# A change to a kernel

A Trainium2 kernel in raw Bass. Each change is traced through the code before it is run; then its result is given, and at the end why.

## The inputs

From the reference program:

~~~python
kernel_name = 'mk_adaln_d1_jaxref_r2_f5b9ad'
~~~

The reference program's inputs, by name, type and shape:

~~~text
L0_attn_x: float32 [2, 4096, 512]
L0_attn_win_f: float32 [2048, 512]
L0_attn_wconv_f: float32 [1024, 1, 4]
L0_attn_bconv_f: float32 [1024]
L0_attn_wx_f: float32 [64, 1024]
L0_attn_wdt_f: float32 [1024, 32]
L0_attn_bdt_f: float32 [1024]
L0_attn_Alog_f: float32 [1024, 16]
L0_attn_Dp_f: float32 [1024]
L0_attn_wout_f: float32 [512, 1024]
L0_attn_win_b: float32 [2048, 512]
L0_attn_wconv_b: float32 [1024, 1, 4]
L0_attn_bconv_b: float32 [1024]
L0_attn_wx_b: float32 [64, 1024]
L0_attn_wdt_b: float32 [1024, 32]
L0_attn_bdt_b: float32 [1024]
L0_attn_Alog_b: float32 [1024, 16]
L0_attn_Dp_b: float32 [1024]
L0_attn_wout_b: float32 [512, 1024]
L0_attn_wproj: float32 [512, 1024]
L0_attn_bproj: float32 [512]
L0_ffn_weight: float32 [512, 512]
L0_ffn_bias: float32 [512]
L0_c: float32 [2, 512]
L0_wmod: float32 [512, 3072]
~~~

## The kernel

This version passes the check below. Parts that the changes do not touch are left out, as marked.

~~~python
import concourse.bass as bass
from concourse import mybir
from contextlib import ExitStack
ACT = mybir.ActivationFunctionType
ALU = mybir.AluOpType
AX = mybir.AxisListType
EXP_LN = "natural_log_exp_and_others"
SILU = "silu_and_others"
f32 = mybir.dt.float32
u32 = mybir.dt.uint32
f8 = mybir.dt.float8e4
P = 128
D = 512
DI = 1024
N = 16
TAPS = 4
RANK = 32
# ... lines 18 to 20 left out
T = 512
TT = T // P
KD = D // P
MT = DI // P
NQ = N // 2
POS = MT * NQ
CH_DIR = ROWS // T
CHUNKS = 2 * CH_DIR
CH_SEQ = L // T
HALO = TAPS - 1
W_U = T + HALO
BLK = 32
NBLK = D // BLK
# ... lines 34 to 41 left out
NS, NA, NT = len(STRAIGHT), len(ASIDE), len(TURNED)
PLACES = 4
JOINS = {n: min(n // 2 + LATE, NQ - 1) for n in ASIDE}
HC, HR = 4, NA
KEPT_BEHIND = 4
AHEAD = 6
GROUP = 32
NG = P // GROUP
# ... lines 50 to 68 left out
BANK = {name: bank for name, at, bank in SCHEDULE}
BY_END = [name for name, at, bank in sorted(SCHEDULE, key=lambda entry: entry[1][-1])]
NUM = {name: e for e, name in enumerate(BY_END)}
LAST = {}
for e, (name, at, bank) in enumerate(SCHEDULE):
    earlier = [other for other, _, b in SCHEDULE[:e] if b == bank]
    LAST[name] = (earlier[-1], False) if earlier else ([other for other, _, b in SCHEDULE if b == bank][-1], True)
URGENT = [f"Z{j}" for j in range(MT)] + ["U3"]
# ... lines 77 to 79 left out
BY_ACT = [name for name in sorted(AT, key=lambda name: (TAKE[name], name not in URGENT, NUM[name])) if name[0] != "Y"]
EVA = len(BY_ACT)
NUM_ACT = {name: e for e, name in enumerate(BY_ACT)}
GATED = {7: (("Z", 0),), 15: (("Z", 1),), 23: (("Z", 2),), 31: (("C", 0), ("Z", 3)), 39: (("C", 2), ("Z", 4)),
         47: (("C", 4), ("Z", 5)), 53: (("C", 6), ("Z", 6)), 63: (("Z", 7),)}
# ... lines 85 to 92 stand in the diff
RING = 2
NORM_POS = 54
C_SCALE, C_SHIFT, C_KEEP, C_ROWS = 0, KD, 2 * KD, 2 * KD + 1
MODC = C_ROWS + 2 * TT
XR, XS = ROWS // P, ROWS // P // 2
def setup_stage(nc, io, dram):
    with ExitStack() as ctx:
        sb = lambda name, shape, dt=f32: ctx.enter_context(nc.sbuf_tensor(name, shape, dt))
        sem = lambda name: ctx.enter_context(nc.semaphore(name))
        ident = sb("su_ident", [P, P])
# ... lines 103 to 105 left out
        stack = sb("su_stack", [P, GROUP])
        taps, wtap = sb("su_taps", [P, 2, MT * NG]), sb("su_wtap", [P, 2, MT * NG, GROUP])
# ... lines 108 to 113 left out
        modt = sb("su_modt", [P, CHUNKS + 2, MODC])
# ... lines 115 to 120 left out
        loaded, wout_loaded = sem("su_loaded"), [sem("su_wout_loaded0"), sem("su_wout_loaded1")]
# ... lines 122 to 127 left out
        x_loaded, flip_made = [sem(f"su_x_loaded{k}") for k in range(8)], sem("su_flip_made")
# ... lines 129 to 171 left out
        def _(pool):
            pool.memset(ident[:], 0.0).then_inc(ident_made, 1)
            pool.wait_ge(ident_made, 1)
            pool.affine_select(out=ident[:], in_=ident[:], compare_op=ALU.not_equal, fill=1.0, base=0,
                               pattern=[[-1, P]], channel_multiplier=1).then_inc(ident_made, 1)
# ... lines 177 to 179 left out
            pool.affine_select(out=flip[:], in_=flip[:], compare_op=ALU.not_equal, fill=1.0, base=1 - P,
                               pattern=[[1, P]], channel_multiplier=1).then_inc(flip_made, 1)
            pool.memset(stack[:], 0.0).then_inc(stack_made, 1)
            for k in range(TAPS):
                pool.wait_ge(stack_made, k + 1)
                pool.affine_select(out=stack[:], in_=stack[:], compare_op=ALU.not_equal, fill=1.0, base=-k * GROUP,
                                   pattern=[[-1, GROUP]], channel_multiplier=1).then_inc(stack_made, 1)
# ... lines 187 to 241 left out
        def _(dve):
# ... lines 243 to 299 left out
            for lo, n in ((0, CH_DIR), (CHUNKS, 2)):
                nc.vector.tensor_scalar(modt[:, lo:lo + n, C_ROWS:C_ROWS + TT], by_chunk(rstd[:])[:, 0:n], -1.0, None, ALU.mult)
                ins = nc.vector.tensor_tensor(modt[:, lo:lo + n, C_ROWS + TT:MODC], by_chunk(rstd[:])[:, 0:n], mean[:, 0:n],
                                              ALU.mult)
            ins.then_inc(rows_kept, 1)
def scan_stage(nc, io, dram):
    with ExitStack() as ctx:
        sb = lambda name, shape, dt=f32: ctx.enter_context(nc.sbuf_tensor(name, shape, dt))
        ps = lambda name, shape: ctx.enter_context(nc.psum_tensor(name, shape, f32))
        sem = lambda name: ctx.enter_context(nc.semaphore(name))
        ident = sb("ident", [P, P])
        win_u, wtap = sb("win_u", [P, RING, KD, P]), sb("wtap", [P, RING, NG, GROUP])
        win_z, skip = sb("win_z", [P, 2, KD, P]), sb("skip", [P, 2, P])
        wx, wdt, comb = sb("wx", [P, MT, RANK + 2 * N]), sb("wdt", [RANK, DI]), sb("comb", [P, MT, D])
# ... lines 314 to 319 stand in the diff
        hT = sb("hT", [P, 2, KD, T])
        u = sb("u", [P, 2, MT, T])
        z = sb("z", [P, T])
        dbc = sb("dbc", [P, T])
# ... lines 324 to 327 left out
        hC, hR, turned = sb("hC", [P, HC, T]), sb("hR", [P, HR, T]), sb("turned", [P, NT, T])
        CT = sb("CT", [P, 2, TT, N])
# ... lines 330 to 334 left out
        bg = [ps("bg0", [P, T]), ps("bg1", [P, T]), ps("bg2", [P, T])]
        consts_made, cleared = sem("consts_made"), sem("cleared")
        x_loaded, wx_loaded, wdt_loaded = sem("x_loaded"), sem("wx_loaded"), sem("wdt_loaded")
        comb_loaded = [sem("comb_loaded0"), sem("comb_loaded1")]
        bconv_loaded, modt_loaded = sem("bconv_loaded"), sem("modt_loaded")
        A_loaded = [sem("A_loaded0"), sem("A_loaded1")]
        wu_loaded, wt_loaded = ([sem(f"wu_loaded{k}") for k in range(RING)], [sem(f"wt_loaded{k}") for k in range(RING)])
        pre_stored, hist_stored, tapped_loaded = ([sem("pre_stored0"), sem("pre_stored1")], sem("hist_stored"),
                                                  sem("tapped_loaded"))
# ... lines 344 to 347 left out
        bg_ready, bg_free = sem("bg_ready"), sem("bg_free")
        cur_loaded, hist_made = sem("cur_loaded"), sem("hist_made")
        u_made, z_made = sem("u_made"), sem("z_made")
        dl_exp, dl_ln, delta_made, du_made = sem("dl_exp"), sem("dl_ln"), sem("delta_made"), sem("du_made")
        dA_made, dBu_made, h_made = sem("dA_made"), sem("dBu_made"), sem("h_made")
# ... lines 353 to 359 stand in the diff
        freed = lambda i, name: i * EVA + (PRO + NUM_ACT[name] + 1)
        straight = lambda g, n: g * NS + (len([k for k in STRAIGHT if k < n]) + C0)
        aside = lambda g, n: g * NA + len([k for k in ASIDE if k < n])
        side = lambda g, n: g * len(SIDE) + len([k for k in SIDE if k < n])
        ring = lambda g, q: (g * NQ + q) % AHEAD
        KEEPING = [q for q in range(NQ) if 2 * q in STRAIGHT or 2 * q + 1 in STRAIGHT]
        kept = lambda g, q: g * len(KEEPING) + len([k for k in KEEPING if k < q])
# ... lines 367 to 375 stand in the diff
                sp.dma_start(wtap[:, m % RING].rearrange("p j c -> p (j c)"),
# ... lines 377 to 386 stand in the diff
                sp.dma_start(comb[:, half * TT:(half + 1) * TT, :],
                             dram["comb"][d][:, half * TT * D:(half + 1) * TT * D]).then_inc(comb_loaded[half], 16)
            def load_z(d, j):
                sp.dma_start(win_z[:, j % 2].rearrange("p k c -> p (k c)"), io["win"][d, MT + j]).then_inc(wz_loaded[j % 2], 16)
                sp.dma_start(skip[:, j % 2], dram["skip"][d, j]).then_inc(sk_loaded[j % 2], 16)
            def load_steps(d):
                sp.dma_start(wdt[:], io["wdtT"][d]).then_inc(wdt_loaded, 16)
                sp.dma_start(bdt[:], io["bdt"][:, d, :]).then_inc(wdt_loaded, 16)
            def load_BC(s, stored, last, turned, d):
                sp.dma_start(dram["bc"][s], dbc[RANK:RANK + 2 * N, :]).then_inc(dbc_stored, 16)
# ... lines 397 to 414 left out
            def chunk(i, s, rows, row0, d, d1, d2):
                for p in range(POS):
# ... lines 417 to 430 left out
                    if p % NQ == 1 and j > 0:
                        sp.wait_ge(bg_ready, ready(i, f"Y{j - 1}"))
                        load_z(d if j < MT - 1 else d1, (j + 1) % MT)
                    for tt in range(TT):
                        if p == TAKE[f"O{tt}"]:
                            sp.wait_ge(bg_free, freed(i, f"O{tt}"))
                            sp.dma_start(dram["part"][bass.ds(i * KD + tt, 1)].rearrange("a p t -> p (a t)"),
                                         outev[:, tt % 2, :]).then_inc(out_stored[tt % 2], 16)
                    if p == TAKE["O0"]:
                        sp.dma_start(cur[:], dram["modt"][:, 2:, :][:, bass.ds(i, 1), :].rearrange("p a c -> p (a c)")).then_inc(cur_loaded, 16)
                    for m in range(MT):
                        if p == AT[f"C{m}"][-1] + 1:
# ... lines 443 to 449 stand in the diff
                        if p == AT[f"U{m}"][-1] + 1 and m + RING < MT:
                            sp.wait_ge(bg_ready, ready(i, f"U{m}"))
                            load_wu(d1, m + RING)
                        if p == TAKE[f"U{m}"]:
# ... lines 454 to 462 stand in the diff
                        store_hist(s)
                    if p == TAKE["C7"] + 1:
                        sp.wait_ge(bg_free, freed(i, "C7"))
                        sp.dma_start(bconv[:], io["bconv"][:, d2, :]).then_inc(bconv_loaded, 16)
                    if p == TAKE["D7"] + 1:
                        sp.wait_ge(bg_free, freed(i, "D7"))
                        load_steps(d1)
                    if p == AT["X"][-1] + 1:
                        sp.wait_ge(bg_ready, ready(i, "X"))
                        sp.dma_start(wx[:], io["wx"][d2]).then_inc(wx_loaded, 16)
                    if p == POS - 1:
                        sp.wait_ge(bg_free, freed(i, "X"))
# ... lines 475 to 528 stand in the diff
                    chunk(q * 2 + s, s, "x", q * (2 * T) + (2 + s) * T, 0, 0, 0)
            chunk(CH_DIR - 2, 0, "x_reversed", 0, 0, 0, 1)
            chunk(CH_DIR - 1, 1, "x_reversed", T, 0, 1, 1)
            with sp.Fori(0, half) as q:
                for s in range(2):
                    chunk(q * 2 + (CH_DIR + s), s, "x_reversed", q * (2 * T) + (2 + s) * T, 1, 1, 1)
            for s in range(2):
                chunk(CHUNKS - 2 + s, s, "x", 0, 1, 1, 1)
            for tt in range(TT):
                sp.wait_ge(bg_free, EVA * CHUNKS + PRO + tt + 1)
                sp.dma_start(dram["part"][CHUNKS * KD + tt], outev[:, tt % 2, :]).then_inc(out_stored[tt % 2], 16)
            for k in range(2):
                sp.wait_ge(out_stored[k], 32 * (CHUNKS + 1) + O0)
            sp.wait_ge(x_loaded, 16 * TT * (CHUNKS + 2))
            for q in range(NQ):
# ... lines 544 to 573 stand in the diff
            pool.memset(z[:], 0.0).then_inc(consts_made, 1)
            for started, count in ((h_made, H0), (hC_made, C0), (hC_used, U0), (hR_used, R0), (state_saved, S0),
                                   (z_made, Z0), (hist_made, 1), (dA_made, DU0)):
                pool.sem_inc(started, count)
            def steps(g, m, s, made):
                pool.wait_ge(dl_ln, g + 1)
                pool.tensor_tensor(delta[:, m % 2, :], sp_a[:], sp_r[:], ALU.add).then_inc(delta_made, 1)
                pool.wait_ge(delta_made, g + 1)
                if m == 0:
                    pool.wait_ge(u_made, made)
                pool.tensor_tensor(du[:, m % 2, :], delta[:, m % 2, :], u[:, s, m, :], ALU.mult).then_inc(du_made, 1)
            steps(0, 0, 0, MT)
            for i in range(CHUNKS):
                s = i % 2
                for j in range(MT):
                    g = i * MT + j
                    pool.wait_ge(du_made, g + 1)
                    for q in range(NQ):
                        p = j * NQ + q
                        pool.wait_ge(h_made, g * N + 2 * (q + 1 - AHEAD) + H0)
                        before, pair = divmod(g * NQ + q - AHEAD, NQ)
# ... lines 595 to 614 left out
                        if q == 6:
                            m, ms = (j + 1, s) if j + 1 < MT else (0, 1 - s)
# ... lines 617 to 620 left out
        def _(act):
            def take_step(made, bank, g, m):
                act.wait_ge(bg_ready, made)
                if g > 0:
                    act.wait_ge(delta_made, g)
                act.activation(sp_r[:], bank[:], ACT.Relu, bias=bdt[:, m:m + 1])
                act.activation(sp_a[:], bank[:], ACT.Abs, bias=bdt[:, m:m + 1]).then_inc(bg_free, 1)
            def step_exp(taken):
                act.wait_ge(bg_free, taken)
                act.activation(sp_a[:], sp_a[:], ACT.Exp, scale=-1.0).then_inc(dl_exp, 1)
            def step_ln(g):
                act.wait_ge(dl_exp, g + 1)
                act.activation(sp_a[:], sp_a[:], ACT.Ln, bias=1.0).then_inc(dl_ln, 1)
            def take_hT(made, bank, k, slot, table):
                act.wait_ge(bg_ready, made)
                act.activation(hT[:, slot, k, :], bank[:], ACT.Identity, scale=table[:, C_SCALE + k:C_SCALE + k + 1],
# ... lines 637 to 647 stand in the diff
                act.wait_ge(bg_ready, made)
                act.activation(u[:, s, m, :], bank[:], ACT.Identity, bias=bconv[:, m:m + 1]).then_inc(bg_free, 1)
            def silu_u(taken, m, count, s):
                act.wait_ge(bg_free, taken)
                both = u[:, s, m:m + count, :].rearrange("p m t -> p (m t)")
                act.activation(both, both, ACT.Silu).then_inc(u_made, count)
            def take_z(made, bank, g):
                act.wait_ge(bg_ready, made)
                act.wait_ge(gated, g + 1)
                act.copy(z[:], bank[:]).then_inc(bg_free, 1)
            def silu_z(taken):
                act.wait_ge(bg_free, taken)
                act.activation(z[:], z[:], ACT.Silu).then_inc(z_made, 1)
            def take_dbc(made, bank):
                act.wait_ge(bg_ready, made)
                act.copy(dbc[0:RANK + 2 * N, :], bank[0:RANK + 2 * N, :]).then_inc(bg_free, 1)
            def take_CT(made, bank, slot):
                act.wait_ge(bg_ready, made)
                rows = bank[:].rearrange("p (t n) -> p t n", t=TT)
                act.copy(CT[:, slot], rows[:, :, RANK + N:RANK + 2 * N]).then_inc(bg_free, 1)
            def take_turned(made, bank, n, s):
                act.wait_ge(bg_ready, made)
                for tt in range(TT):
                    ins = act.mul(turned[:, TURNED.index(n), tt * P:(tt + 1) * P], bank[:, tt * P:(tt + 1) * P],
                                  CT[:, s, tt, n:n + 1])
                ins.then_inc(bg_free, 1)
# ... lines 674 to 691 stand in the diff
                if before in STRAIGHT:
                    act.wait_ge(hC_made, straight(tile, before + 1))
                    if before % 2 == 0 and before + 1 in STRAIGHT:
                        act.wait_ge(state_saved, kept(tile, before // 2 + 1) + S0)
                else:
                    act.wait_ge(h_made, tile * N + before + 1 + H0)
                act.activation(place(n)[:], delta[:, j % 2, :], ACT.Exp,
                               scale=A[:, i % 2, j * N + n:j * N + n + 1]).then_inc(dA_made, 1)
            def keep_state(g, j, n):
                if n in SIDE:
                    act.wait_ge(h_made, g * N + n + 1 + H0)
                    act.copy(state[:, j * N + n:j * N + n + 1], dBu[:, ring(g, n // 2), n % 2, T - 1:T]).then_inc(side_saved, 1)
            def take(name, i, s, g):
                kind, k, made, bank = name[0], int(name[1:] or 0), ready(i, name), bg[BANK[name]]
                if kind == "D":
                    if k == 0:
                        act.wait_ge(wdt_loaded, i * 32 + 64)
                    take_step(made, bank, g + 1, k)
                if kind == "O":
                    if k == 0:
# ... lines 712 to 721 stand in the diff
                    take_dbc(made, bank)
                if kind == "T":
                    take_turned(made, bank, k % N, s)
                if kind == "K":
                    take_CT(made, bank, 1 - s)
                if kind == "H":
# ... lines 728 to 766 stand in the diff
                act.wait_ge(bg_free, freed(i - 1, "K"))
                act.wait_ge(A_loaded[s], i // 2 * 16 + 16)
                for j in range(MT):
                    g = i * MT + j
                    m, ms = (j + 1, s) if j + 1 < MT else (0, 1 - s)
                    act.wait_ge(delta_made, g + 1)
                    for q in range(NQ):
# ... lines 774 to 800 left out
                        for tt in range(TT):
                            if p == NORM_POS + tt:
                                normalize(i + 2, tt, cur)
            take_yT(MT * CHUNKS - 1, EV * (CHUNKS - 1) + PRO + NUM["Y6"] + 1)
            act.wait_ge(gain_loaded, CHUNKS * 16 + 16)
            for tt in range(TT):
                take_out(EV * CHUNKS + PRO + tt + 2, bg[tt % 2], CHUNKS, tt, CHUNKS * 32 + (tt // 2) * 16 + O0)
        @block.tensor
        def _(pe):
            def bank_free(i, name):
                before, earlier = LAST[name]
                c = i - 1 if earlier else i
                if before[0] == "Y":
                    pe.wait_ge(gated, c * MT + (int(before[1:]) + 2 if before != "Y7" else 1))
# ... lines 815 to 826 stand in the diff
                per = len(range(m % RING, MT, RING))
                pe.wait_ge(wu_loaded[m % RING], (c * per + m // RING + 1) * 16)
                if m == 0 and c > 0:
                    pe.wait_ge(bg_free, freed(c - 2, "H3"))
                for k in ks:
                    ins = nc.tensor.matmul(bank[:], win_u[:, m % RING, k, :], hT[:, slot, k, :],
                                           start=(k == 0), stop=(k == KD - 1))
                if ks[-1] == KD - 1:
# ... lines 835 to 849 stand in the diff
                pe.wait_ge(wz_loaded[j % 2], loads)
                for k in ks:
                    ins = nc.tensor.matmul(bank[:], win_z[:, j % 2, k, :], hT[:, slot, k, :],
                                           start=(k == 0), stop=(k == KD - 1))
# ... lines 854 to 862 stand in the diff
                    ins.then_inc(bg_ready, 1)
            def transpose_C(bank):
                for tt in range(TT):
                    ins = nc.tensor.matmul(bank[:, tt * P:(tt + 1) * P], dbc[:, tt * P:(tt + 1) * P], ident[:],
                                           start=True, stop=True, is_transpose=True, skip_group_check=True)
                ins.then_inc(bg_ready, 1)
            def transpose_state(bank, g, n):
                pe.wait_ge(h_made, g * N + n + 1 + H0)
                for tt in range(TT):
                    ins = nc.tensor.matmul(bank[:, tt * P:(tt + 1) * P], dBu[:, ring(g, n // 2), n % 2, tt * P:(tt + 1) * P],
                                           ident[:], start=True, stop=True, is_transpose=True, skip_group_check=True)
                ins.then_inc(bg_ready, 1)
# ... lines 875 to 907 left out
            def background(i, s, p):
                for name, at, own in SCHEDULE:
                    bank, kind, k = bg[own], name[0], int(name[1:] or 0)
                    for piece in range(len(at)):
# ... lines 912 to 928 left out
                        if kind == "X":
                            project_dbc(bank, i + 1, 1 - s, part(MT))
                        if kind == "K":
                            pe.wait_ge(bg_free, freed(i, "X"))
                            transpose_C(bank)
                        if kind == "D":
                            if k == 0:
                                pe.wait_ge(bg_free, freed(i, "X"))
                                pe.wait_ge(wdt_loaded, i * 32 + 64)
                            project_step(bank, k)
                        if kind == "O":
                            project_out(bank, i, k, 1 - s, part(MT))
                        if kind == "H":
# ... lines 942 to 957 stand in the diff
                    pe.wait_ge(bg_free, PRO_NUM["X"] + 1)
                    transpose_C(bank)
                if name == "D0":
                    pe.wait_ge(bg_free, PRO_NUM["X"] + 1)
                    pe.wait_ge(wdt_loaded, 32)
                    project_step(bank, 0)
            pe.wait_ge(bg_free, PRO)
            for i in range(CHUNKS):
                s = i % 2
                for j in range(MT):
                    g = i * MT + j
                    for q in range(NQ):
# ... lines 970 to 976 left out
                        for n in (2 * q, 2 * q + 1):
                            if n in STRAIGHT:
                                pe.wait_ge(hC_made, straight(g, n + 1))
                                add_state(hC[:, (j * NS + STRAIGHT.index(n)) % HC, :], n == 0).then_inc(hC_used, 1)
            pe.wait_ge(bg_free, EVA * CHUNKS + PRO)
            turn_back(bg[OWN_BANK], MT * CHUNKS - 1, MT - 1, 1, 64 * CHUNKS + 16, EVA * CHUNKS + PRO)
            for tt in range(TT):
                if tt >= 2:
                    pe.wait_ge(bg_free, EVA * CHUNKS + PRO + tt - 1)
                project_out(bg[tt % 2], CHUNKS, tt, 1, range(MT))
        @block.vector
        def _(dve):
            def gate(made, bank, g, m, s):
                dve.wait_ge(bg_ready, made)
# ... lines 991 to 997 stand in the diff
                    g = i * MT + j
                    if i % CH_SEQ:
                        dve.wait_ge(side_saved, side(g - MT + 1, 0))
                    for q in range(NQ):
# ... lines 1002 to 1004 left out
                        for k in range(2):
# ... lines 1006 to 1008 left out
                            to = dBu[:, ring(g, q), k, :] if n in SIDE else place(n)[:]
                            nc.vector.tensor_tensor_scan(to, place(n)[:], dBu[:, ring(g, q), k, :],
# ... lines 1011 to 1033 left out
def final_stage(nc, io, dram, out):
    PAIRS = ROWS // (2 * P)
    HALF = PAIRS // NB
    SLOTS = 4
    with ExitStack() as ctx:
        sb = lambda name, shape, dt=f32: ctx.enter_context(nc.sbuf_tensor(name, shape, dt))
        ps = lambda name, shape: ctx.enter_context(nc.psum_tensor(name, shape, f32))
        sem = lambda name: ctx.enter_context(nc.semaphore(name))
        ident = sb("f_ident", [P, P])
# ... lines 1043 to 1052 left out
        scale = sb("f_scale", [P, 2, 4 * NBLK])
# ... lines 1054 to 1059 left out
        per = ps("f_per", [P, 3, 4 * NBLK])
        amax, own, rscale = per[:, 0, :], per[:, 1, :], per[:, 2, :]
        consts_made, small, wmod_loaded, w_in = sem("f_consts"), sem("f_small"), sem("f_wmodl"), sem("f_win")
# ... lines 1063 to 1066 left out
        loaded = [sem(f"f_loaded{k}") for k in range(SLOTS)]
# ... lines 1068 to 1128 left out
        def _(pool):
            pool.memset(ident[:], 0.0).then_inc(consts_made, 1)
            pool.wait_ge(consts_made, 1)
            pool.affine_select(out=ident[:], in_=ident[:], compare_op=ALU.not_equal, fill=1.0, base=0,
                               pattern=[[-1, P]], channel_multiplier=1)
# ... lines 1134 to 1162 left out
        def _(act):
# ... lines 1164 to 1174 left out
            def normalize(r, a):
                act.wait_ge(stats_made, r + 1)
                wait_past(act, nrm_made, r)
                act.activation(rstd[:], mv[:, :, 1], ACT.Ln, bias=eps[:, 0:1]).then_inc(log_made, 1)
                act.wait_ge(log_made, r + 1)
                act.activation(rstd[:], rstd[:], ACT.Exp, scale=-0.5).then_inc(rstd_made, 1)
                act.wait_ge(rstd_made, r + 1)
                act.mul(minus_rstd[:], rstd[:], -1.0).then_inc(negated, 1)
                act.wait_ge(negated, r + 1)
                for t in range(2):
                    ins = act.mul(nb[:, t:t + 1], mv[:, t, 0:1], minus_rstd[:, t:t + 1])
                ins.then_inc(nb_made, 1)
                act.wait_ge(nb_made, r + 1)
                wait_past(act, ratio_made, r - 1)
                for t in range(2):
                    ins = act.activation(nrm[:, a % 2, t, :], x1[:, a % SLOTS, t, :], ACT.Identity, scale=rstd[:, t:t + 1],
                                         bias=nb[:, t:t + 1])
                ins.then_inc(nrm_made, 1)
# ... lines 1193 to 1372 left out
def program(nc, io, out):
    dram = {
        "comb": nc.dram_tensor("comb_scratch", (2, P, MT * D), f32).ap(),
        "wtap": nc.dram_tensor("wtap_scratch", (2, MT, P, NG * GROUP), f32).ap(),
        "pre": nc.dram_tensor("pre_scratch", (2, MT, P, W_U), f32).ap(),
        "skip": nc.dram_tensor("skip_scratch", (2, MT, P, P), f32).ap(),
        "modt": nc.dram_tensor("mod_scratch", (P, CHUNKS + 2, MODC), f32).ap(),
        "gain": nc.dram_tensor("gain_scratch", (P, CHUNKS, 2 * KD), f32).ap(),
        "A": nc.dram_tensor("A_scratch", (P, 2, MT * N), f32).ap(),
        "bc": nc.dram_tensor("bc_scratch", (2, 2 * N, T), f32).ap(),
        "part": nc.dram_tensor("part_scratch", ((CHUNKS + 1) * KD, P, T), f32).ap(),
# ... lines 1384 to 1387 left out
def kernel(**inputs):
# ... lines 1389 to 1393 left out
    columns = lambda w: w.reshape(MT, P, -1).transpose(1, 0, 2)
    layouts = {
        "x": a["L0_attn_x"].reshape(ROWS, D),
        "x_reversed": a["L0_attn_x"].reshape(ROWS, D)[::-1],
        "cT": a["L0_c"].T,
        "wmod": a["L0_wmod"],
        "win": np.stack([w.T.reshape(KD, P, 2 * MT, P).transpose(2, 1, 0, 3).reshape(2 * MT, P, KD * P)
# ... lines 1401 to 1406 stand in the diff
        "bdt": np.stack([columns(w)[:, :, 0] for w in both("bdt")], 1),
        "Alog": np.stack([columns(w).reshape(P, MT * N) for w in both("Alog")], 1),
        "Dp": np.stack([columns(w)[:, :, 0] for w in both("Dp")], 1),
        "wout": np.stack(both("wout")),
# ... lines 1411 to 1413 left out
        "bias": a["L0_ffn_bias"],
    }
    nc = bacc.Bacc("TRN2", target_bir_lowering=False, num_devices=1, dynamic_dma_scratch_size=8192)
    arrays, io = {}, {}
    for name, v in layouts.items():
        arrays[f"in_{name}"] = np.ascontiguousarray(v)
        io[name] = nc.dram_tensor(f"in_{name}", v.shape, mybir.dt.from_np(v.dtype), kind="ExternalInput").ap()
# ... lines 1421 to 1424 left out
~~~

## The check

Each version is built for the chip and then run in the instruction-level simulator with its race detector on. The run must end, and the outputs must be finite and agree with the reference within bounds. A version can fail by a data race, a semaphore race, a deadlock, NaN or inf, wrong values, a read of memory that it has not written, or a refusal by the build. The simulator fills memory that was never written with NaN and refuses most reads of bytes that still belong to an earlier tile.

## Change 1, to the kernel above

~~~diff
--- before.py
+++ after.py
@@ -85,8 +85,7 @@
 assert all(TAKE[f"{kind}{m + (kind == 'C')}"] < p + (kind == "Z") and (kind == "C" or p // NQ == m) for p in GATED for kind, m in GATED[p])
 assert sorted(m for p in GATED for kind, m in GATED[p] if kind == "C") == list(range(0, MT, 2))
 assert sorted(m for p in GATED for kind, m in GATED[p] if kind == "Z") == list(range(MT))
-PROLOGUE = (["H0", "H1", "H2", "H3", "U0", "U1", "U2", "C0", "U3", "C1", "U4", "C2", "U5", "C3", "U6", "C4", "U7", "C5",
-             "C6", "C7", "X", "K", "D0", "H0'", "H1'", "H2'", "H3'"])
+PROLOGUE = ([f"H{k}" for k in range(KD)] + [f"U{m}" for m in range(MT)] + ["X", "D0", "K"] + [f"H{k}'" for k in range(KD)])
 PRO = len(PROLOGUE)
 PRO_NUM = {name: e for e, name in enumerate(PROLOGUE)}
 assert all(LAST[name][0][0] != "Y" for name in LAST if LAST[name][1])
@@ -314,6 +313,7 @@
         bconv, bdt, A = sb("bconv", [P, MT]), sb("bdt", [P, MT]), sb("A", [P, 2, MT * N])
         modt, cur = sb("modt", [P, 2, MODC]), sb("cur", [P, MODC])
         gain = sb("gain", [P, 2 * KD])
+        taps = sb("taps", [P, MT, TAPS])
         xin, tapped = comb[:, 0:TT, :], comb[:, TT:2 * TT, :]
         pre, hist = sb("pre", [P, 2, T]), sb("hist", [P, MT, HALO])
         outev = pre
@@ -353,7 +353,7 @@
         hR_made, hR_used, side_saved = sem("hR_made"), sem("hR_used"), sem("side_saved")
         hC_made, hC_used, state_saved = sem("hC_made"), sem("hC_used"), sem("state_saved")
         yT_taken, gated = sem("yT_taken"), sem("gated")
-        gain_loaded, tapped_too = sem("gain_loaded"), sem("tapped_too")
+        gain_loaded, taps_loaded, conv_added = sem("gain_loaded"), sem("taps_loaded"), sem("conv_added")
         block = ctx.enter_context(nc.Block())
         H0, C0, U0, R0, S0, Z0, O0, DU0 = 2 * AHEAD, HC, HC, HR, 2, 1, 16, 1
         ready = lambda i, name: i * EV + (PRO + NUM[name] + 1)
@@ -367,9 +367,9 @@
         place = lambda n: dA[n % PLACES]
         @block.sync
         def _(sp):
-            def load_x(rows, row0):
+            def load_x(rows, row0, place=xin):
                 for tt in range(TT):
-                    sp.dma_start(xin[:, tt, :], io[rows][bass.ds(row0 + tt * P, P), :]).then_inc(x_loaded, 16)
+                    sp.dma_start(place[:, tt, :], io[rows][bass.ds(row0 + tt * P, P), :]).then_inc(x_loaded, 16)
             def load_wu(d, m):
                 sp.dma_start(win_u[:, m % RING].rearrange("p k c -> p (k c)"), io["win"][d, m]).then_inc(wu_loaded[m % RING], 16)
             def load_wt(d, m):
@@ -377,10 +377,10 @@
                              dram["wtap"][d, m]).then_inc(wt_loaded[m % RING], 16)
             def store_pre(par, m):
                 sp.dma_start(dram["pre"][par, m][:, HALO:], pre[:, m % 2, :]).then_inc(pre_stored[m % 2], 16)
-            def load_tapped(par, m, place=tapped, there=tapped_loaded):
+            def load_tapped(par, m):
                 rows = dram["pre"][par, m].rearrange("(j c) w -> c j w", c=GROUP)
                 for k in range(TAPS):
-                    sp.dma_start(place[k * GROUP:(k + 1) * GROUP, :, :], rows[:, :, k:k + T]).then_inc(there, 16)
+                    sp.dma_start(tapped[k * GROUP:(k + 1) * GROUP, :, :], rows[:, :, k:k + T]).then_inc(tapped_loaded, 16)
             def store_hist(par):
                 sp.dma_start(dram["pre"][par].rearrange("m p w -> p m w")[:, :, 0:HALO], hist[:]).then_inc(hist_stored, 16)
             def load_comb(d, half):
@@ -443,7 +443,7 @@
                             sp.wait_ge(bg_ready, ready(i, f"C{m}"))
                             if m + 1 < MT:
                                 load_wt(d1, m + 1)
-                                sp.wait_ge(pre_stored[(m + 1) % 2], i * 64 + ((m + 1) // 2) * 16 + 80)
+                                sp.wait_ge(pre_stored[(m + 1) % 2], i * 64 + ((m + 1) // 2) * 16 + 16)
                                 load_tapped(1 - s, m + 1)
                             else:
                                 load_comb(d, 1)
@@ -454,9 +454,9 @@
                             sp.wait_ge(bg_free, freed(i, f"U{m}"))
                             store_pre(1 - s, m)
                             if m == 0:
-                                sp.wait_ge(hist_stored, i * 16 + 48)
+                                sp.wait_ge(hist_stored, i * 16 + 16)
                                 sp.dma_start(A[:, 1 - s], dram["A"][:, d1, :]).then_inc(A_loaded[1 - s], 16)
-                                sp.wait_ge(pre_stored[0], i * 64 + 80)
+                                sp.wait_ge(pre_stored[0], i * 64 + 16)
                                 load_tapped(1 - s, 0)
                     if p == TAKE["U7"] + 1:
                         sp.wait_ge(hist_made, i * MT + 2 * MT + 1)
@@ -475,54 +475,28 @@
                         load_BC(1 - s, i * 16 + 32, i * MT + MT - 1, ready(i, "H3"), d)
             for k in range(2):
                 sp.sem_inc(out_stored[k], O0)
+            sp.dma_start(modt[:], dram["modt"][:, 0:2, :]).then_inc(modt_loaded, 16)
             load_x("x", 0)
-            sp.dma_start(modt[:], dram["modt"][:, 0:2, :]).then_inc(modt_loaded, 16)
+            for m in range(RING):
+                load_wu(0, m)
+            sp.dma_start(taps[:], io["taps"]).then_inc(taps_loaded, 16)
+            load_x("x", T, tapped)
             sp.dma_start(cur[:], dram["modt"][:, 1, :]).then_inc(cur_loaded, 16)
             sp.dma_start(gain[:], dram["gain"][:, 0, :]).then_inc(gain_loaded, 16)
-            for m in range(RING):
-                load_wu(0, m)
-            for m in range(RING):
-                load_wt(0, m)
             sp.dma_start(bconv[:], io["bconv"][:, 0, :]).then_inc(bconv_loaded, 16)
             sp.dma_start(wx[:], io["wx"][0]).then_inc(wx_loaded, 16)
             load_steps(0)
             sp.dma_start(A[:, 0], dram["A"][:, 0, :]).then_inc(A_loaded[0], 16)
             load_z(0, 0)
             sp.dma_start(skip[:, 1], dram["skip"][0, 7]).then_inc(sk_loaded[1], 16)
-            sp.wait_ge(consts_made, 2)
-            for par in range(2):
-                store_hist(par)
-            sp.wait_ge(bg_ready, PRO_NUM["H3"] + 1)
-            load_x("x", T)
-            sp.wait_ge(hist_stored, 32)
-            for m in range(MT + 1):
-                if m + RING < MT:
-                    sp.wait_ge(bg_ready, PRO_NUM[f"U{m}"] + 1)
-                    load_wu(0, m + RING)
-                if m < MT:
-                    sp.wait_ge(bg_free, PRO_NUM[f"U{m}"] + 1)
-                    store_pre(0, m)
-                if m == 0:
-                    continue
-                before = m - 1
-                if before >= 2:
-                    sp.wait_ge(bg_ready, PRO_NUM[f"C{before - 2}"] + 1)
-                    load_wt(0, before)
-                sp.wait_ge(pre_stored[before % 2], (before // 2) * 16 + 16)
-                if before % 2:
-                    load_tapped(0, before, hC, tapped_too)
-                else:
-                    load_tapped(0, before)
+            for m in range(RING, MT):
+                sp.wait_ge(bg_ready, PRO_NUM[f"U{m - RING}"] + 1)
+                load_wu(0, m)
             sp.wait_ge(hist_made, MT + 1)
             store_hist(1)
-            sp.wait_ge(bg_ready, PRO_NUM["C7"] + 1)
-            load_comb(0, 1)
-            sp.wait_ge(bg_free, PRO_NUM["C7"] + 1)
-            sp.dma_start(bconv[:], io["bconv"][:, 0, :]).then_inc(bconv_loaded, 16)
-            sp.wait_ge(bg_ready, PRO_NUM["X"] + 1)
-            sp.dma_start(wx[:], io["wx"][0]).then_inc(wx_loaded, 16)
             sp.wait_ge(bg_free, PRO_NUM["X"] + 1)
             load_BC(0, 16, None, PRO, 0)
+            load_comb(0, 1)
             half = CH_DIR // 2 - 1
             with sp.Fori(0, half) as q:
                 for s in range(2):
@@ -544,30 +518,29 @@
                 sp.wait_ge(B_loaded[q], 16 * (CHUNKS + 1))
                 sp.wait_ge(C_loaded[q], 16 * (CHUNKS + 1))
             for k in range(RING):
-                for loaded in (wu_loaded, wt_loaded):
-                    sp.wait_ge(loaded[k], 16 * len(range(k, MT, RING)) * (CHUNKS + 1))
+                sp.wait_ge(wu_loaded[k], 16 * len(range(k, MT, RING)) * (CHUNKS + 1))
+                sp.wait_ge(wt_loaded[k], 16 * len(range(k, MT, RING)) * CHUNKS)
             for k in range(2):
                 sp.wait_ge(wz_loaded[k], 64 * CHUNKS + 16 * (1 - k))
                 sp.wait_ge(sk_loaded[k], 64 * CHUNKS + 16)
                 sp.wait_ge(A_loaded[k], 8 * CHUNKS + 16 * (1 - k))
                 sp.wait_ge(comb_loaded[k], 16 * (CHUNKS + 1))
-                sp.wait_ge(pre_stored[k], 64 * (CHUNKS + 1))
-            sp.wait_ge(hist_stored, 16 * (CHUNKS + 3))
-            sp.wait_ge(tapped_loaded, 16 * TAPS * MT * CHUNKS + 8 * TAPS * MT)
+                sp.wait_ge(pre_stored[k], 64 * CHUNKS)
+            sp.wait_ge(hist_stored, 16 * (CHUNKS + 1))
+            sp.wait_ge(tapped_loaded, 16 * TAPS * MT * CHUNKS)
             sp.wait_ge(wdt_loaded, 32 * (CHUNKS + 1))
             sp.wait_ge(gain_loaded, 16 * (CHUNKS + 1))
             sp.wait_ge(cur_loaded, 16 * (CHUNKS + 1))
-            sp.wait_ge(tapped_too, 8 * TAPS * MT)
-            sp.wait_ge(bconv_loaded, 16 * (CHUNKS + 2))
-            sp.wait_ge(wx_loaded, 16 * (CHUNKS + 2))
+            sp.wait_ge(taps_loaded, 16)
+            sp.wait_ge(bconv_loaded, 16 * (CHUNKS + 1))
+            sp.wait_ge(wx_loaded, 16 * (CHUNKS + 1))
         @block.gpsimd
         def _(pool):
             pool.memset(ident[:], 0.0).then_inc(consts_made, 1)
             pool.wait_ge(consts_made, 1)
             pool.affine_select(out=ident[:], in_=ident[:], compare_op=ALU.not_equal, fill=1.0, base=0,
-                               pattern=[[-1, P]], channel_multiplier=1)
+                               pattern=[[-1, P]], channel_multiplier=1).then_inc(consts_made, 1)
             pool.memset(state[:], 0.0)
-            pool.memset(hist[:], 0.0)
             pool.memset(u[:, 1], 0.0)
             pool.memset(turned[:], 0.0)
             pool.memset(dbc[:], 0.0)
@@ -637,11 +610,11 @@
                                bias=table[:, C_SHIFT + k:C_SHIFT + k + 1]).then_inc(bg_free, 1)
             def take_u(made, bank, c, m, stored):
                 act.wait_ge(bg_ready, made)
-                if m < 2 and c > 0:
+                if m < 2:
                     act.wait_ge(out_stored[m], c * 32 + O0)
                 act.wait_ge(hist_stored, stored)
-                if c > 0 or m >= 2:
-                    act.wait_ge(pre_stored[m % 2], c * 64 + (m // 2) * 16)
+                if c > 1 or m >= 2:
+                    act.wait_ge(pre_stored[m % 2], c * 64 + (m // 2) * 16 - 64)
                 act.mul(hist[:, m, :], bank[:, T - HALO:T], cur[:, C_KEEP:C_KEEP + 1]).then_inc(hist_made, 1)
                 act.copy(pre[:, m % 2, :], bank[:]).then_inc(bg_free, 1)
             def take_conv(made, bank, m, s):
@@ -674,18 +647,18 @@
             def take_out(made, bank, c, tt, stored):
                 act.wait_ge(bg_ready, made)
                 act.wait_ge(out_stored[tt % 2], stored)
-                if tt < 2:
-                    act.wait_ge(pre_stored[tt], c * 64 + 64)
+                if tt < 2 and c > 0:
+                    act.wait_ge(pre_stored[tt], c * 64)
                 act.activation(outev[:, tt % 2, :], bank[:], ACT.Identity, scale=gain[:, tt:tt + 1],
                                bias=gain[:, KD + tt:KD + tt + 1]).then_inc(bg_free, 1)
             def take_yT(g, last_read):
                 act.wait_ge(hC_used, straight(g + 1, 0))
                 act.wait_ge(bg_ready, last_read)
                 act.copy(yt[:], yT[:]).then_inc(yT_taken, 1)
-            def normalize(c, tt, table):
+            def normalize(c, tt, table, place=xin):
                 if tt == 0:
                     act.wait_ge(x_loaded, c * (16 * TT) + 16 * TT)
-                act.activation(xin[:, tt, :], xin[:, tt, :], ACT.Identity, scale=table[:, C_ROWS + tt:C_ROWS + tt + 1],
+                act.activation(place[:, tt, :], place[:, tt, :], ACT.Identity, scale=table[:, C_ROWS + tt:C_ROWS + tt + 1],
                                bias=table[:, C_ROWS + TT + tt:C_ROWS + TT + tt + 1]).then_inc(ln_done, 1)
             def step_dA(g, i, j, n):
                 before, tile = (n - PLACES, g) if n >= PLACES else (n - PLACES + N, g - 1)
@@ -712,10 +685,10 @@
                         act.wait_ge(gain_loaded, i * 16 + 16)
                     take_out(made, bank, i, k, i * 32 + (k // 2) * 16 + O0)
                 if kind == "U":
-                    take_u(made, bank, i + 1, k, i * 16 + 48)
+                    take_u(made, bank, i + 1, k, i * 16 + 16)
                 if kind == "C":
                     if k == 0:
-                        act.wait_ge(bconv_loaded, i * 16 + 32)
+                        act.wait_ge(bconv_loaded, i * 16 + 16)
                     take_conv(made, bank, k, 1 - s)
                 if kind == "X":
                     act.wait_ge(dbc_stored, i * 16 + 16)
@@ -728,39 +701,29 @@
                     take_hT(made, bank, k, s, cur)
                 if kind == "Z":
                     take_z(made, bank, g)
-            nc.scalar.preload_act_table_set(EXP_LN)
-            act.wait_ge(consts_made, 2)
-            act.wait_ge(cleared, 1)
             act.wait_ge(modt_loaded, 16)
             for tt in range(TT):
                 normalize(0, tt, modt[:, 0, :])
+            for k in range(KD):
+                e = PRO_NUM[f"H{k}"]
+                take_hT(e + 1, bg[e % 3], k, 0, modt[:, 0, :])
+            for tt in range(TT):
+                normalize(1, tt, modt[:, 1, :], tapped)
+            nc.scalar.preload_act_table_set(SILU)
+            act.wait_ge(bconv_loaded, 16)
+            for m in range(MT):
+                act.wait_ge(bg_free, PRO_NUM[f"U{m}"] + 1)
+                act.activation(u[:, 0, m, :], u[:, 0, m, :], ACT.Silu, bias=bconv[:, m:m + 1]).then_inc(u_made, 1)
+            nc.scalar.preload_act_table_set(EXP_LN)
+            act.wait_ge(consts_made, 3)
+            act.wait_ge(cleared, 1)
+            take_dbc(PRO_NUM["X"] + 1, bg[PRO_NUM["X"] % 3])
+            act.wait_ge(wdt_loaded, 32)
+            take_step(PRO_NUM["D0"] + 1, bg[PRO_NUM["D0"] % 3], 0, 0)
+            take_CT(PRO_NUM["K"] + 1, bg[PRO_NUM["K"] % 3], 0)
+            step_exp(PRO_NUM["D0"] + 1)
+            step_ln(0)
             act.wait_ge(cur_loaded, 16)
-            act.wait_ge(bconv_loaded, 16)
-            for e, name in enumerate(PROLOGUE):
-                bank, k = bg[e % 2], int(name[1:2] or 0)
-                if name[0] == "H" and e < KD:
-                    take_hT(e + 1, bank, k, 0, modt[:, 0, :])
-                elif name[0] == "H":
-                    take_hT(e + 1, bank, k, 1, modt[:, 1, :])
-                elif name[0] == "U":
-                    take_u(e + 1, bank, 0, k, 32)
-                elif name[0] == "C":
-                    take_conv(e + 1, bank, k, 0)
-                    if k == MT - 1:
-                        nc.scalar.preload_act_table_set(SILU)
-                        silu_u(e + 1, 0, MT, 0)
-                        nc.scalar.preload_act_table_set(EXP_LN)
-                elif name == "X":
-                    take_dbc(e + 1, bank)
-                elif name == "K":
-                    take_CT(e + 1, bank, 0)
-                else:
-                    act.wait_ge(wdt_loaded, 32)
-                    take_step(e + 1, bank, 0, 0)
-                    step_exp(e + 1)
-                    step_ln(0)
-                    for tt in range(TT):
-                        normalize(1, tt, modt[:, 1, :])
             act.wait_ge(bg_free, PRO)
             for i in range(CHUNKS):
                 s = i % 2
@@ -815,12 +778,12 @@
                 else:
                     pe.wait_ge(bg_free, freed(c, before))
             def bank_free_before(e):
-                if e >= 2:
-                    pe.wait_ge(bg_free, e - 1)
-            def transpose_x(bank, k, c):
+                if e >= 3:
+                    pe.wait_ge(bg_free, e - 2)
+            def transpose_x(bank, k, c, place=xin):
                 pe.wait_ge(ln_done, c * TT + TT)
                 for tt in range(TT):
-                    ins = nc.tensor.matmul(bank[:, tt * P:(tt + 1) * P], xin[:, tt, k * P:(k + 1) * P], ident[:],
+                    ins = nc.tensor.matmul(bank[:, tt * P:(tt + 1) * P], place[:, tt, k * P:(k + 1) * P], ident[:],
                                            start=True, stop=True, is_transpose=True, skip_group_check=True)
                 ins.then_inc(bg_ready, 1)
             def project_u(bank, c, m, slot, ks):
@@ -835,15 +798,10 @@
                     ins.then_inc(bg_ready, 1)
             def convolve(bank, c, m):
                 per = len(range(m % RING, MT, RING))
-                pe.wait_ge(wt_loaded[m % RING], (c * per + m // RING + 1) * 16)
-                place = tapped
-                if c == 0:
-                    pe.wait_ge(tapped_too if m % 2 else tapped_loaded, (m // 2 + 1) * (16 * TAPS))
-                    place = hC if m % 2 else tapped
-                else:
-                    pe.wait_ge(tapped_loaded, (c * MT + (m + 1 - MT // 2)) * (16 * TAPS))
+                pe.wait_ge(wt_loaded[m % RING], ((c - 1) * per + m // RING + 1) * 16)
+                pe.wait_ge(tapped_loaded, ((c - 1) * MT + m + 1) * (16 * TAPS))
                 for j in range(NG):
-                    ins = nc.tensor.matmul(bank[j * GROUP:(j + 1) * GROUP, :], wtap[:, m % RING, j, :], place[:, j, :],
+                    ins = nc.tensor.matmul(bank[j * GROUP:(j + 1) * GROUP, :], wtap[:, m % RING, j, :], tapped[:, j, :],
                                            start=True, stop=True)
                 ins.then_inc(bg_ready, 1)
             def project_z(bank, j, slot, loads, ks):
@@ -854,9 +812,12 @@
                 if ks[-1] == KD - 1:
                     ins.then_inc(bg_ready, 1)
             def project_dbc(bank, c, s, ms):
-                pe.wait_ge(wx_loaded, c * 16 + 16)
-                pe.wait_ge(u_made, c * MT + ms[-1] + 1)
+                pe.wait_ge(wx_loaded, c * 16 if c > 0 else 16)
+                if c > 0:
+                    pe.wait_ge(u_made, c * MT + ms[-1] + 1)
                 for m in ms:
+                    if c == 0:
+                        pe.wait_ge(u_made, m + 1)
                     ins = nc.tensor.matmul(bank[0:RANK + 2 * N, :], wx[:, m, :], u[:, s, m, :],
                                            start=(m == 0), stop=(m == MT - 1))
                 if ms[-1] == MT - 1:
@@ -942,16 +903,16 @@
                             transpose_x(bank, k, i + 2)
             pe.wait_ge(consts_made, 2)
             for e, name in enumerate(PROLOGUE):
-                bank, k = bg[e % 2], int(name[1:2] or 0)
+                bank, k = bg[e % 3], int(name[1:2] or 0)
                 bank_free_before(e)
-                if name[0] == "H":
-                    transpose_x(bank, k, 0 if e < KD else 1)
+                if name[0] == "H" and e < KD:
+                    transpose_x(bank, k, 0)
+                if name[0] == "H" and e >= KD:
+                    transpose_x(bank, k, 1, tapped)
                 if name[0] == "U":
                     if k == 0:
                         pe.wait_ge(bg_free, PRO_NUM["H3"] + 1)
                     project_u(bank, 0, k, 0, range(KD))
-                if name[0] == "C":
-                    convolve(bank, 0, k)
                 if name == "X":
                     project_dbc(bank, 0, 0, range(MT))
                 if name == "K":
@@ -991,7 +952,24 @@
                 dve.wait_ge(z_made, g + 1 + Z0)
                 nc.vector.tensor_tensor(u[:, s, m, :], bank[:], z[:], ALU.mult).then_inc(gated, 1)
             nc.vector.memset(yT[:], 0.0).then_inc(cleared, 1)
-            dve.wait_ge(consts_made, 2)
+            dve.wait_ge(consts_made, 3)
+            dve.wait_ge(taps_loaded, 16)
+            for m in range(MT):
+                e, into = PRO_NUM[f"U{m}"], u[:, 0, m, :]
+                dve.wait_ge(bg_ready, e + 1)
+                nc.vector.tensor_scalar(into, bg[e % 3][:], taps[:, m, HALO:TAPS], None, ALU.mult).then_inc(conv_added, 1)
+                nc.vector.tensor_copy(hist[:, m, :], bg[e % 3][:, T - HALO:T]).then_inc(hist_made, 1)
+                for back in range(1, TAPS):
+                    dve.wait_ge(conv_added, m * HALO + back)
+                    nc.vector.scalar_tensor_tensor(into[:, back:], bg[e % 3][:, 0:T - back], taps[:, m, HALO - back:TAPS - back],
+                                                   into[:, back:], ALU.mult, ALU.add).then_inc(conv_added if back < HALO else bg_free, 1)
+            dve.wait_ge(modt_loaded, 16)
+            dve.wait_ge(bg_free, PRO_NUM["K"] + 1)
+            for k in range(KD):
+                e = PRO_NUM[f"H{k}'"]
+                dve.wait_ge(bg_ready, e + 1)
+                nc.vector.tensor_scalar(hT[:, 1, k, :], bg[e % 3][:], modt[:, 1, C_SCALE + k:C_SCALE + k + 1],
+                                        modt[:, 1, C_SHIFT + k:C_SHIFT + k + 1], ALU.mult, ALU.add).then_inc(bg_free, 1)
             for i in range(CHUNKS):
                 s = i % 2
                 for j in range(MT):
@@ -1401,6 +1379,7 @@
                          for w in both("win")]),
         "wconv": np.stack([w.reshape(MT * NG, GROUP, TAPS).transpose(2, 1, 0).reshape(P, MT * NG)
                            for w in both("wconv")], 1),
+        "taps": columns(a["L0_attn_wconv_f"]),
         "bconv": np.stack([columns(w)[:, :, 0] for w in both("bconv")], 1),
         "wx": np.stack([w.T.reshape(MT, P, -1).transpose(1, 0, 2) for w in both("wx")]),
         "wdtT": np.stack([w.T for w in both("wdt")]),
~~~

### Trace

1. Hunks in the diff's order.
- PROLOGUE becomes H0-H3, U0-U7, X, D0, K, H0'-H3'. The convolution events go and PRO becomes 19.
- SBUF tile `taps` [P, 8, 4] is added, 128 bytes per partition.
- `tapped_too` goes; `taps_loaded` and `conv_added` come.
- `load_x` gains `place`; `load_tapped` loses its place and semaphore arguments.
- In `chunk`, the constants for `pre_stored` and `hist_stored` drop.
- The SP prologue is rewritten. Both x loads go out without a wait between them, the second into `tapped`. The prologue stores of `pre`, the loads of `wtap` and the second loads of `bconv` and `wx` go.
- The closing waits change. Pool increments `consts_made` on the `affine_select` and drops the `hist` memset.
- `take_u`, `take_out`, `normalize` and the thresholds in `take` change.
- ACT's prologue is unrolled, and the convolution and the H' takes move to DVE.
- PE uses three banks (`e % 3`), and `convolve`, `project_dbc` and `transpose_x` change.
- DVE gains tap sums into `u[:, 0]`, copies into `hist` and the H' takes. The input `taps` is added.

2. Bank recycling. PE event e writes `bg[e % 3]` after `bg_free >= e - 2`. For e=3 that is count 1, H0's evacuation. For e=12 (X) it is count 10, U5's. For e=18 it is 16, H0''s. Do the increments come in event order when two engines make them? U0 waits for `PRO_NUM["H3"] + 1` = 4, so DVE's increments 5 to 12 follow ACT's four. X reaches its last matmul only after `u_made` 8, which follows `bg_free` 12. D0 and K are taken by ACT as 14 and 15. DVE's H' takes begin with `dve.wait_ge(bg_free, PRO_NUM["K"] + 1)`, count 15. The counts are unambiguous.

3. DVE tap sums. For each m, `tensor_scalar` gives `conv_added` 3m+1, back=1 waits for that and gives 3m+2, back=2 gives 3m+3, and back=3 waits for 3m+3 and increments `bg_free`. Each in-place read after write is therefore waited for, as the Trainium skill's vector page requires. Each operation has one PSUM input, and the scalars are [P, 1] in SBUF. Output column t receives tap 3-back times column t-back, with zero history, which is right for the start of a sequence. The SiLU waits for event `U{m}` on `bg_free` and adds `bconv`. The `hist` copy precedes the `bg_free` instruction on the in-order VectorE queue.

4. Is `hist` without `C_KEEP` right? The old code multiplied by `cur[:, C_KEEP]` of chunk 1. A plain copy is equal if chunk 1 continues chunk 0. `L` is in left-out lines, so this is not settled here; `if i % CH_SEQ` suggests several chunks per sequence.

5. `hist_stored` now counts one prologue store. Chunk 0's `take_u` and the `tapped` load need 16; chunk 1 needs 32, after chunk 0's `store_hist`. The end is 16*(CHUNKS+1). `hist_made` is 1+8 at the prologue store, matching `MT + 1`.

6. `pre_stored` starts from zero. In chunk 0, m=0 needs 16 on slot 0, the first store. `take_u` for c=1, m=2 waits for 64+16-64 = 16, which is that slot's m=0 store. For c=2, m=0 it waits for 64, all four earlier stores. `take_out` with c=1 waits for 64. The end is `64 * CHUNKS`. These agree.

7. `wx_loaded` and `bconv_loaded`. Chunk 0's X has c=1 and waits for 16, the initial load; c=2 waits for 32, the reload after chunk 0's X. `bconv` waits for `i * 16 + 16`, likewise. The prologue's SiLU reads of `bconv` finish before X's last matmul, so before any reload. The reload of `wt` for m=0 is among left-out lines.

8. Pool and `consts_made`. The ident memset makes 1, the `affine_select` 2, and the memset of `z` 3. PE waits for 2, and ACT and DVE for 3. `ident` is ready for the transposes.

9. `tapped` aliases `comb[:, TT:2 * TT, :]`. Could `load_comb(0, 1)` overwrite chunk 1's rows before H3'? It follows `load_BC(0, 16, None, PRO, 0)`, whose argument `turned` is PRO; the body's wait is left out, while chunk's call passes `ready(i, "H3")` there, a `bg_ready` value. This points to a wait for all prologue transposes but cannot be closed on the printed lines.

10. `x_loaded`. SP issues `load_x("x", 0)`, four DMAs of 16 each, total 64. Then come `modt`, two `load_wu`, `taps`, and `load_x("x", T, tapped)`, four more DMAs on the same semaphore. ACT's first `normalize` executes `act.wait_ge(x_loaded, c * (16 * TT) + 16 * TT)` with c=0, which is 64. Does anything hold the second group until that wait has passed? The removed line `sp.wait_ge(bg_ready, PRO_NUM["H3"] + 1)` did so before. No wait on SP now stands between the groups, and the loads of `modt`, weights and `taps` are not waited on by SP.

11. Does issue order settle it? The Trainium skill's DMA page says completion is not FIFO per issuing engine. It says that two DMAs in flight on one semaphore can satisfy the count before the earlier one has landed. So 64 can be made of, say, three groups from the first load and sixteen increments from the second. ACT would then normalize `xin` rows still being written. Later uses at c=1 wait for 128, the sum of both, which is unambiguous. Only the first wait is exposed.

12. Other shared counts in the new prologue: `wu_loaded[k]` takes m and m+2, but m+2 is issued after `bg_ready` for U m, which follows PE's wait. `wdt_loaded` is waited for at the full 32. `comb_loaded` is split by half. None has the pattern of step 10.

13. Weighing. The count at `x_loaded` is structural: on every schedule two unordered groups of increments can meet the first wait for 64, and this is met at the very start of the scan stage. The dependent unsafe read of `xin` is the same fault seen as a data race, but the cause is the wait. The open points of steps 4 and 9 rank far lower. The forecast is that the race detector reports a semaphore race on `x_loaded`.

Verdict before the run: it fails with a semaphore race (chance of passing: 9 in 100).

### Result

The version failed with a semaphore race.

~~~text
SemaphoreRace: Activation (I-15883) waits for semaphore $141 x_loaded >= 64, which can be met by SP (I-570) (incremented it to 16), SP (I-571) (incremented it to 32), SP (I-572) (incremented it to 48), SP (I-573) (incremented it to 64) and also by SP (I-577) (incremented it to 80), SP (I-578) (incremented it to 96), SP (I-579) (incremented it to 112), SP (I-580) (incremented it to 128): on hardware the wait may pass after either.
~~~

## Trying a fix

Steps 10 and 11 found it: SP's I-570 to I-573 are `load_x("x", 0)`, I-577 to I-580 `load_x("x", T, tapped)`, and Activation's I-15883 is the c=0 wait for 64. The second group must be issued only after the first group's 64 increments.

~~~diff
--- before.py
+++ after.py
@@ -481,4 +481,5 @@
                 load_wu(0, m)
             sp.dma_start(taps[:], io["taps"]).then_inc(taps_loaded, 16)
+            sp.wait_ge(x_loaded, 16 * TT)
             load_x("x", T, tapped)
             sp.dma_start(cur[:], dram["modt"][:, 1, :]).then_inc(cur_loaded, 16)
~~~

SP now issues the second group only after all 64 increments of the first, so every increment past 64 is ordered after those that the c=0 wait counts. Totals stay the same, no tile is added, and the wait depends only on DMAs already issued, so it cannot deadlock. The remaining risk is a fault hidden so far: the plain `hist` copy, or left-out waits in `load_BC` and the first `load_wt` of a chunk. Chance of passing: 80 in 100.

The patched version passed the check.

The run confirms that the fault is gone and that nothing hidden behind it fails the check; the patched version was not run on a chip. The patch cures it with more order than needed. It gives up the overlap of the two x loads and holds back SP's later prologue loads, from `cur` on. "must be issued only after" is too strong: a second semaphore would also separate the counts. The `load_BC` and `load_wt` risks were guesses at left-out lines.

## Why change 1 failed

The deciding rule comes from the Trainium skill's DMA page: completion is not FIFO per issuing engine, and a count shared by DMAs in flight can be reached before the earlier has landed. Before the change, `sp.wait_ge(bg_ready, PRO_NUM["H3"] + 1)` protected the load: H3's transpose needs `ln_done`, hence the passed wait for 64. The fault could give wrong values on a chip: that page reports stale reads on trn2 from this sharing. This kernel was not run on one.

The trace in hindsight. The forecast was right. Steps 10 and 11 decided it, by looking for an SP wait between the two groups and then applying the completion rule.

One statement is false. Step 10 says "Then come `modt`, two `load_wu`, `taps`". The new code issues `modt` before `load_x("x", 0)`. Only three DMAs lie between the groups, which fits the ids 574 to 576, likely those. The verdict is unaffected.

Step 11's "Only the first wait is exposed" stands for the prologue: chunk loads follow `sp.wait_ge(bg_free, PRO_NUM["X"] + 1)`, and ACT takes X after its wait for 128.

Steps 4 and 9 rested on left-out lines. The failing run settles neither; the patched version keeps both places, and it passed the check.

To carry over. When a change issues a second group of DMAs earlier on a semaphore where a wait counts only a first group, check that something orders the second issue after the wait for the first, or after the first group's own increments. Otherwise reaching that count does not prove that the first group has landed; a semaphore of its own for the second group also removes the fault.
